# A change to a kernel

A Trainium2 kernel in raw Bass. Each change is traced through the code before it is run; then its result is given, and at the end why.

## The inputs

From the reference program:

~~~python
kernel_name = 'mk_decoder_postln_d1_seqx_r4_7557f7'
~~~

The reference program's inputs, by name, type and shape:

~~~text
x: float32 [16, 128, 1024]
ctx_4096: float32 [16, 128, 1024]
L0_attn_w_q: float32 [1024, 1024]
L0_attn_w_k: float32 [1024, 1024]
L0_attn_w_v: float32 [1024, 1024]
L0_attn_w_out: float32 [1024, 1024]
L0_xattn_weight: float32 [128, 128, 3]
L0_ffn_w_gate: float32 [2752, 1024]
L0_ffn_w_up: float32 [2752, 1024]
L0_ffn_w_down: float32 [1024, 2752]
~~~

## The kernel

This version passes the check below. Parts that the changes do not touch are left out, as marked.

~~~python
from contextlib import ExitStack
import numpy as np
import concourse.bass as bass
from concourse import mybir
P = 128
B, S, D = 16, 128, 1024
H, HD = 16, 64
KT = D // P
I = 2752
IT = -(-I // P)
HALF = 512
WCH = 16
# ... lines 13 to 38 left out
class Steps:
    def __init__(self, eng, sem):
        self.eng, self.sem, self.start, self.turn, self.n = eng, sem, 0, 0, 0
    def done(self, ins):
        ins.then_inc(self.sem, 1)
        self.n += 1
        return self.n
    def wait(self, n):
        self.eng.wait_ge(self.sem, self.start + self.turn + n)
    def loop(self, turn, per):
        self.start, self.turn, self.n, self.per = self.start + self.n, turn * per, 0, per
# ... lines 50 to 52 left out
        self.start, self.turn, self.n = self.start + turns * self.per, 0, 0
DVE_TURN = {"sum": 19, "cut": 25}
POOL_TURN = {"sum": 5, "cut": 5}
DVE_TURN2 = 19
def decoder(nc, x, xT_in, ctx, wqT, wkT, wvT, woT, w_ffn, conv_w, cos, sin, causal, ident, out):
# ... lines 58 to 60 left out
    with ExitStack() as stack:
# ... lines 62 to 65 left out
        ps = stack.enter_context(nc.psum_tensor("ps", [P, 8, HALF], F32))
# ... lines 67 to 72 left out
        w_parts = weights[:, 0:4 * KT].rearrange("p j n -> p (j n)").bitcast(F16) \
            .rearrange("p (m k a n) -> p m k a n", m=4, k=KT, a=2)
        xres = weights[:, 4 * KT]
        oT = weights[:, 4 * KT + 1].bitcast(F16).rearrange("p (a t n) -> p a t n", a=2, t=KT)
# ... lines 77 to 111 left out
        undo_out = sb("undo_out", [P, 1], F32)
        undo = sb("undo", [P, 3, 2], F32)
# ... lines 114 to 118 left out
        qkT = sb("qkT", [P, 2, 4, P], F32)
# ... lines 120 to 179 left out
        xres_loaded = sem("xres_loaded")
# ... lines 181 to 191 left out
        pj_full = [sem("pj_full0"), sem("pj_full1")]
        pj_free = [sem("pj_free0"), sem("pj_free1")]
        roped = sem("roped")
        scores_full = sem("scores_full")
# ... lines 196 to 201 left out
        oT_ready = sem("oT_ready")
# ... lines 203 to 244 left out
        out_stored = sem("out_stored")
        def wch_uses(b, mode, c):
            return b * (SUMS // 2) + c // 2 if mode == "sum" else b * (CUTS // 2) + (PASS * (SUMS - CUTS) // 2 + c // 2)
# ... lines 248 to 256 stand in the diff
        squares = idle_tern.bitcast(BF16)[:, 0:D]
        ones = idle_tern.bitcast(F32)[:, D // 2:D // 2 + P]
        def raw_wait(eng, n):
            m, t = (n - 2) // KT, (n - 2) % KT
            if n >= 2 and m < 3:
                if t == KT - 1 and m == 0:
                    eng.wait_ge(q1_full, 2)
                elif t == KT - 1:
                    eng.wait_ge(pj_full[1], m + 1)
                else:
                    eng.wait_ge(raw_used, (KT - 1) * m + t + 1)
        PJ, TR, SC, OB = 0, 2, 4, 6
        NORM = 4
        TH, AC = 4, 6
        def turns(eng, body, steps=None, per=None, alone=1):
            for mode, lo, hi in (("sum", 0, PASS), ("cut", PASS, B - 2)):
                body(lo, mode, True, True)
                if mode == "sum" and alone > 1:
                    for b in range(1, alone):
                        body(b, mode, True, True)
                    lo = alone - 1
# ... lines 278 to 283 left out
            body(B - 2, "plain", True, False)
            body(B - 1, "plain", False, False)
        block = stack.enter_context(nc.Block())
        @block.sync
        def _(sp):
# ... lines 289 to 306 left out
            sp.dma_start(sim_dram[:, 0, 0:1], zrow[0:B], allow_slow_non_contiguous=True).then_inc(sims_stored, 16)
# ... lines 308 to 316 left out
            def store_x1(n, src):
                sp.wait_ge(x1_ready, n + 1)
                sp.dma_start(x1_dram[bass.ds(n, 1)].rearrange("o s d -> s (o d)"), src).then_inc(x1_stored, 16)
            def turn(b, mode, has_next, has_next2):
# ... lines 321 to 331 left out
                second = isinstance(b, int) and b == 1
                if mode != "plain" and not second:
                    w_load(0)
                    w_load(1)
                if has_next2:
                    sp.wait_ge(parts_ready, b + 2)
                    if isinstance(b, int) and b == 0:
# ... lines 339 to 342 left out
                row = ctx[bass.ds(b, 1)].rearrange("o (p j) c -> p (o j) c", j=8)
                sp.dma_start(ctx9[:, 0:8], row).then_inc(ctx_loaded, 16)
                sp.dma_start(ctx9[0:P - 1, 8:9], row[1:P, 0:1]).then_inc(ctx_loaded, 16)
# ... lines 346 to 351 stand in the diff
                    sp.dma_start(xres, x[bass.ds(b, 1)].rearrange("o s d -> s (o d)")).then_inc(xres_loaded, 16)
                else:
                    for w in range(2):
                        sp.wait_ge(pj_full[w], pj_uses(B - 1, 5) + 1)
# ... lines 356 to 365 left out
                if has_next and not has_next2:
# ... lines 367 to 370 left out
                    sp.wait_ge(parts_ready, B)
# ... lines 372 to 383 left out
                if not has_next:
                    sp.wait_ge(pair_free[0], 1)
                    load_x1(1)
                    store_x1(b - 1, xres)
                sp.wait_ge(sims_ready, b + 1)
                for j, row in ((0, 1), (1, 2), (1, 0)):
                    off = 1 if row == 0 else 0
                    dst = sim_dram[bass.ds(b, 1), row, off:off + D].rearrange("o (p t) -> p (o t)", t=8)
# ... lines 392 to 398 stand in the diff
            sp.wait_ge(sims_stored, 16 * (3 * B + 1))
            def turn2(i, load):
                if load:
# ... lines 402 to 405 left out
                if isinstance(i, int) and i == B - 1:
                    for c in range(2):
                        half = slice(c * HALF, (c + 1) * HALF)
                        sp.wait_ge(out_ready, B + c)
# ... lines 410 to 414 left out
            with sp.Fori(1, B - 2) as i:
                turn2(i, True)
            turn2(B - 2, False)
            turn2(B - 1, False)
            sp.wait_ge(out_stored, 16 * (B + 1))
        @block.tensor
        def _(pe):
# ... lines 422 to 427 left out
            def product(bank, partsT, weights, half, split=None, tiles=range(KT)):
                for t in tiles:
                    if split is not None:
                        pe.wait_ge(w_split, split + t + 1)
                    for a, w in ((0, 0), (0, 1), (1, 0)):
                        ins = nc.tensor.matmul(ps[:, bank], partsT[:, a, t], weights[:, t, w, half * HALF:(half + 1) * HALF],
                                               start=(t == 0 and a + w == 0), stop=(t == KT - 1 and a == 1))
                return ins
            def qkv(n, j, part=None):
# ... lines 437 to 444 left out
                if part != 1:
                    pe.wait_ge(pj_free[j % 2], pj_uses(n, j))
                tiles = range(KT) if part is None else range(part * KT // 2, (part + 1) * KT // 2)
                ins = product(PJ + j % 2, xT, w_parts[:, m], half, tiles=tiles)
                if part != 0:
                    ins.then_inc(pj_full[j % 2], 1)
# ... lines 451 to 460 left out
            def xq_T(n, uses):
                pe.wait_ge(xq_ready, n + 1)
                if not (isinstance(uses, int) and uses == 0):
                    pe.wait_ge(pair_free[1], uses)
                bank = ps[:, 2].bitcast(BF16)
                for t in range(KT):
                    ins = nc.tensor.transpose(bank[:, t * P:(t + 1) * P], xq[:, t * P:(t + 1) * P], idb[:])
                ins.then_inc(pair_full[1], 1)
            def w_total(m):
                pe.wait_ge(w_squared, KT * (m + 1))
                if m >= 2:
                    pe.wait_ge(w_norm_sum, m - 1)
                nc.tensor.matmul(ps[:, NORM + m % 2, 0:KT], ones, wsq[:, m], start=True, stop=True).then_inc(w_norm, 1)
            def first_qkv(m):
                at = (PJ, TR, PJ)[m]
                if m == 2:
                    for half in range(2):
                        pe.wait_ge(pj_free[half], 1)
                for h in range(KT // 2):
# ... lines 480 to 483 left out
                    for xb, bank in ((v, at), (x_in, OB)) if m == 0 else ((v, at),):
                        if bank == OB and h == 0:
                            pe.wait_ge(x_loaded, 16)
# ... lines 487 to 492 stand in the diff
                                                       start=(t == 0), stop=(t == KT - 1))
                                if t == KT - 1 and bank == OB:
                                    ins.then_inc(q1_full, 1)
                                elif t == KT - 1:
# ... lines 497 to 504 stand in the diff
                def proj(j, part=None):
                    if has_next:
                        qkv(b + 1, j, part)
                def qk_T(u):
                    pe.wait_ge(roped, 4 if isinstance(b, int) and b == 0 else b * 4 + (2 * u + 2))
                    transposes(tr_pair(b, u), [s[:, (4 * u + t) * P:(4 * u + t + 1) * P] for s in (q, k) for t in range(4)])
                def scores(u):
                    for w in range(2):
                        pe.wait_ge(tr_free[w], tr_pair(b, u) + 1)
                    pe.wait_ge(scores_free, b * 4 + 2 * u)
                    if isinstance(b, int) and b == 0:
                        pe.wait_ge(w_norm_sum, 4)
                    for t in range(4):
                        for r in range(2):
                            ins = nc.tensor.matmul(ps[:, SC + r, t * P:(t + 1) * P], qkT[64 * r:64 * r + 64, 0, t],
                                                   qkT[64 * r:64 * r + 64, 1, t], start=True, stop=True)
                    ins.then_inc(scores_full, 1)
                def prob_T(u):
                    pe.wait_ge(prob_ready, b * 4 + (2 * u + 2))
                    transposes(tr_pair(b, 2 + u), [prob[:, r, t] for r in range(2) for t in range(4)])
                def pv(u):
                    for w in range(2):
                        pe.wait_ge(tr_free[w], tr_pair(b, 2 + u) + 1)
                    for c in range(2):
                        pe.wait_ge(pj_free[c], pj_uses(b, 4 + c) + 1)
                    pe.wait_ge(oT_ready, b * 2)
                    if isinstance(b, int) and b == 0:
                        pe.wait_ge(q1_free, u + 1)
                    if isinstance(b, int) and b == PASS and u == 0:
# ... lines 534 to 540 left out
                def out_proj(n, c, bank, split=None):
                    pe.wait_ge(oT_ready, n * 2 + 2)
                    product(bank + c, oT, w_parts[:, 3], c, split).then_inc(pj_full[c], 1)
                if not has_next:
                    qk_T(0)
                    pe.wait_ge(convw_ready, 1)
                    for c in range(2):
                        pe.wait_ge(pj_free[c], pj_out(b - 1))
                    conv(0, 0)
                    scores(0)
                    qk_T(1)
                    out_proj(b - 1, 0, OB)
                    scores(1)
                    prob_T(0)
                    out_proj(b - 1, 1, OB)
                    pe.wait_ge(pj_free[0], pj_out(b - 1) + 1)
                    pv(0)
                    prob_T(1)
                    pe.wait_ge(pj_free[1], pj_out(b - 1) + 1)
                    pv(1)
                    out_proj(b, 0, OB)
                    xq_T(0, 0)
                    out_proj(b, 1, OB)
                    return
                if isinstance(b, int) and b == 0:
                    qk_T(0)
                    proj(1)
                    scores(0)
                    qk_T(1)
                    proj(3)
                    scores(1)
# ... lines 572 to 590 stand in the diff
                    pe.wait_ge(oT_ready, b * 2)
                    nc.tensor.matmul(ps[:, OB, 0:3], ones, abs_sum[:, 0:3], start=True, stop=True).then_inc(abs_summed, 1)
                scores(0)
                qk_T(1)
                proj(1)
                scores(1)
                prob_T(0)
                proj(2)
                pv(0)
                proj(3)
                prob_T(1)
                proj(4)
                pv(1)
                proj(5)
# ... lines 605 to 611 stand in the diff
            for m in range(3):
                first_qkv(m)
            w_total(3)
            pe.wait_ge(const_in, 64)
            turns(pe, turn, alone=2)
            def turn2(i, has_next):
                pe.wait_ge(pair_free[1], i * 4 + 1)
                for c, (at, n) in enumerate(CHUNKS):
# ... lines 620 to 622 left out
                    for a, w8m in enumerate((gate8, up8)):
                        for t in range(KT):
                            ins = nc.tensor.matmul(ps[:, 2 * w + a, 0:n], xqT[:, t], w8m[:, t, at:at + n],
                                                   start=(t == 0), stop=(t == KT - 1))
                        ins.then_inc((gate_full, pair_full)[a][w], 1)
                if has_next:
                    conv(i + 1, i * 4 + 4)
                if isinstance(i, int) and i == 0:
                    pe.wait_ge(padded, 2)
                    for c in range(2):
                        pe.wait_ge(pj_free[c], pj_out(B - 1) + 1)
                for u, (lo, hi) in enumerate(HT_USES):
                    w = u % 2
                    if not (isinstance(i, int) and i == 0 and u < 2):
                        pe.wait_ge(trh_free[w], i * 2 + u // 2)
                    pe.wait_ge(hq_ready, i * 4 + HQ_NEEDS[u])
                    bank = ps[:, TH + w].bitcast(BF16)
                    for t in range(lo, hi):
                        ins = nc.tensor.transpose(bank[:, (t - lo) * P:(t - lo + 1) * P], hq[:, t * P:(t + 1) * P], idb[:])
                    ins.then_inc(trh_full[w], 1)
                if not (isinstance(i, int) and i == 0):
# ... lines 644 to 674 left out
        def _(act):
            def copy_bank(w, pair, dst):
                act.wait_ge(tr_full[w], pair + 1)
                nc.scalar.copy(dst, ps[:, TR + w].rearrange("p (t n) -> p t n", t=4)).then_inc(tr_free[w], 1)
            def high_x(n):
                act.wait_ge(x_scale, n + 1)
                act.wait_ge(pj_full[1], pj_uses(n - 1, 5) + 1)
                nc.scalar.mul(xT[:, 0].rearrange("p t n -> p (t n)"), x_in[:], xfit[:, 4:5]).then_inc(parts_high, 1)
            def v_chunk(n, c):
                act.wait_ge(pj_full[c], pj_uses(n, 4 + c) + 1)
                if isinstance(n, int) and n == 0:
                    act.wait_ge(w_scale, 3)
                    nc.scalar.mul(v[:, c * HALF:(c + 1) * HALF], ps[:, PJ + c], scale0[:, 2:3]) \
                        .then_inc(pj_free[c], 3 if c == 0 else 1)
                else:
                    act.wait_ge(pv_full, n * 2)
                    nc.scalar.mul(v[:, c * HALF:(c + 1) * HALF], ps[:, PJ + c], FOLD).then_inc(pj_free[c], 1)
# ... lines 692 to 695 left out
            def high_w(n):
                m, t = n // KT, n % KT
                act.wait_ge(w_scale, m + 1)
                raw_wait(act, n)
                if n >= 2:
                    act.wait_ge(w_split, n - 1)
                nc.scalar.mul(w_parts[:, m, t, 0], raw_w(n), wnorm[:, m, 2:3]).then_inc(w_high, 1)
# ... lines 703 to 707 left out
            def turn(b, mode, has_next, has_next2):
                first = isinstance(b, int) and b == 0
                def abs_chunk(c):
                    if mode == "sum":
                        act.wait_ge(wch_loaded[c % 2], b * (16 * SUMS // 2) + 16 * (c // 2 + 1))
                        nc.scalar.activation(wch[:, c % 2], wch[:, c % 2], ACT.Abs,
                                             accum_out=abs_part[:, bass.ds(b * SUMS + c, 1)]).then_inc(wch_free[c % 2], 1)
                def sign_chunk(c):
                    if mode == "cut":
                        n = (b - PASS) * CUTS + c
                        act.wait_ge(thr_table, 1)
                        if not (isinstance(n, int) and n == 0):
# ... lines 720 to 728 left out
                def exps(u):
                    for r in range(2):
                        act.wait_ge(max_ready, b * 4 + (2 * u + r + 1))
                        for t in range(4):
                            h = 8 * u + 2 * t + r
                            ins = nc.scalar.activation(prob[:, r, t], prob[:, r, t], ACT.Exp, scale=undo[:, 0, 0:1],
                                                       bias=negmax[:, r, t:t + 1], accum_out=rowsum[:, h:h + 1])
                        ins.then_inc(exp_ready, 1)
                def oT_high_part(u):
                    if u == 0:
                        act.wait_ge(pj_full[1], b * 4 + 3)
                    act.wait_ge(pv_full, b * 2 + (u + 1))
                    nc.scalar.copy(oT[:, 0, 4 * u:4 * u + 4], ps[:, OB + u].rearrange("p (t n) -> p t n", n=P)) \
                        .then_inc(oT_high, 1)
                def ctx_square():
                    act.wait_ge(ctx_loaded, b * 32 + 32)
                    act.wait_ge(dots_ready, b)
                    nc.scalar.square(sq[:], ctx9[:]).then_inc(ctx_squared, 1)
# ... lines 747 to 797 stand in the diff
                    abs_chunk(0)
                sign_chunk(0)
# ... lines 800 to 809 stand in the diff
                abs_chunk(2)
                abs_chunk(3)
                act.wait_ge(pv_full, b * 2 + 1)
                for w in range(2):
                    copy_bank(w, tr_pair(b, 3), probT[:, w])
                abs_chunk(4)
                abs_chunk(5)
                sign_chunk(2)
                prelude = has_next and not has_next2
                if prelude:
# ... lines 820 to 822 left out
                if not has_next:
                    round_x(0)
                    ctx_square()
                if has_next:
                    v_chunk(b + 1, 0)
                if prelude:
                    conv_high_part(0, 2)
                sign_chunk(3)
                if has_next2:
                    high_x(b + 2)
                if has_next:
                    v_chunk(b + 1, 1)
                sign_chunk(4)
                sign_chunk(5)
                abs_chunk(6)
                abs_chunk(7)
            def square(n):
                m, t = n // KT, n % KT
                act.wait_ge(w_in[m][t // 2] if n else w0_first, 16)
                if n:
                    act.wait_ge(w_squared, n)
                nc.scalar.activation(squares, raw_w(n), ACT.Square,
                                     accum_out=wsq[:, m, t:t + 1]).then_inc(w_squared, 1)
            for n in range(3 * KT):
                square(n)
            high_w(KT)
            for t in range(1, 6):
                high_w(KT + t)
                square(3 * KT + t - 1)
# ... lines 852 to 862 stand in the diff
            def turn2(i, has_next):
                for c, (at, n) in enumerate(CHUNKS):
                    w = c % 2
# ... lines 866 to 868 left out
                    if has_next and 1 <= c <= 3:
# ... lines 870 to 874 left out
                if has_next:
                    round_x(i + 1)
            turn2(0, True)
            with act.Fori(1, B - 1) as i:
                turn2(i, True)
            turn2(B - 1, False)
        @block.vector
        def _(dve):
# ... lines 883 to 885 left out
            def rope(n, j, at=None):
                raw = isinstance(n, int) and n == 1 and j in (0, 2)
                if raw:
                    dve.wait_ge(q1_full, j // 2 + 1)
                else:
                    dve.wait_ge(pj_full[j % 2], pj_uses(n, j) + 1)
                dve.wait_ge(roped, n * 4 + (j if at is None else at))
                src = ps[:, OB + j // 2 if raw else PJ + j % 2]
# ... lines 894 to 903 left out
                ins.then_inc(q1_free if raw else pj_free[j % 2], 1)
                if isinstance(n, int) and n == 1:
                    if raw:
                        dve.wait_ge(q1_free, j // 2 + 1)
                    else:
                        dve.wait_ge(pj_free[j % 2], pj_uses(n, j) + 1)
                    dve.wait_ge(tr_full[j % 2], tr_pair(0, j // 2) + 1)
# ... lines 911 to 913 left out
            def x_maximum(n):
                first = isinstance(n, int) and n == 0
                if first:
                    dve.wait_ge(x0_first, 16)
                    dve.wait_ge(x0_loaded, 16)
                else:
                    dve.wait_ge(x_loaded, n * 16)
                    dve.wait_ge(x_max_all, n)
                nc.vector.tensor_reduce(xfit[:, 0:1], v[:] if first else x_in[:], AX_X, ALU.max,
                                        apply_absolute_value=True).then_inc(x_max, 1)
            def x_factors(n):
                dve.wait_ge(x_max_all, n + 1)
                s = st.done(nc.vector.tensor_scalar(xfit[:, 1:2], xfit[:, 6:7], 1e-30, None, ALU.max))
                st.wait(s)
                s = st.done(power(xfit[:, 2:3], xfit[:, 1:2]))
                st.wait(s)
                s = st.done(nc.vector.reciprocal(xfit[:, 3:4], xfit[:, 2:3]))
                st.wait(s)
                nc.vector.tensor_scalar(xfit[:, 4:5], xfit[:, 3:4], FIT, None, ALU.mult).then_inc(x_scale, 1)
                s = st.done(nc.vector.tensor_scalar(xfit[:, 5:6], xfit[:, 2:3], 1.0 / FIT / FOLD, None, ALU.mult))
                st.wait(s)
            def x_undo(slot):
                st.done(nc.vector.scalar_tensor_tensor(out=undo[:, slot, 0:1], in0=xfit[:, 5:6], scalar=xfit[:, 5:6],
                                                       in1=wboth[:, 0:1], op0=ALU.mult, op1=ALU.mult))
                s = st.done(nc.vector.tensor_scalar(undo[:, slot, 1:2], xfit[:, 5:6], wboth[:, 1:2], None, ALU.mult))
                st.wait(s)
            def low_x(n):
                dve.wait_ge(parts_high, n + 1)
                high, low = (xT[:, a].rearrange("p t n -> p (t n)") for a in range(2))
                nc.vector.scalar_tensor_tensor(out=low, in0=x_in[:], scalar=xfit[:, 4:5], in1=high, op0=ALU.mult,
                                               op1=ALU.subtract).then_inc(parts_ready, 2 if isinstance(n, int) and n == 1 else 1)
# ... lines 945 to 1013 left out
            def split_w(m, tiles):
# ... lines 1015 to 1026 left out
            def turn(b, mode, has_next, has_next2):
                first = isinstance(b, int) and b == 0
# ... lines 1029 to 1039 left out
                def mask_max(u):
                    dve.wait_ge(scores_full, b * 2 + (u + 1))
                    dve.wait_ge(tr_full[1], b * 4 if u == 0 else tr_pair(b, 2) + 1)
                    for r in range(2):
                        n = b * 4 + (2 * u + r + 1)
                        nc.vector.tensor_tensor(prob[:, r], ps[:, SC + r].rearrange("p (t n) -> p t n", t=4),
                                                maskb[:].unsqueeze(1).broadcast_to([P, 4, P]), ALU.min).then_inc(scores_free, 1)
                        dve.wait_ge(scores_free, n)
                        s = st.done(nc.vector.tensor_reduce(negmax[:, r], prob[:, r], AX_X, ALU.max))
                        st.wait(s)
                        nc.vector.tensor_scalar(negmax[:, r], negmax[:, r], undo[:, 0, 0:1], -1.0, ALU.mult, ALU.mult) \
                            .then_inc(max_ready, 1)
                def normalise(u):
                    for r in range(2):
                        dve.wait_ge(exp_ready, b * 4 + (2 * u + r + 1))
                        sums = slice(8 * u + r, 8 * u + 8, 2)
                        st.wait(st.done(nc.vector.reciprocal(rinv[:, sums], rowsum[:, sums])))
                        nc.vector.tensor_tensor(prob[:, r], prob[:, r], rinv[:, sums].unsqueeze(2).broadcast_to([P, 4, P]),
                                                ALU.mult).then_inc(prob_ready, 1)
                def oT_low_part(u):
# ... lines 1060 to 1070 stand in the diff
                    dve.wait_ge(pj_full[c], pj_out(n) + 1)
                    half = res[:, c * HALF:(c + 1) * HALF]
                    nc.vector.scalar_tensor_tensor(out=half, in0=ps[:, bank + c], scalar=scalar, in1=half,
                                                   op0=ALU.mult, op1=ALU.add).then_inc(pj_free[c], 1)
                    dve.wait_ge(pj_free[c], pj_out(n) + 1)
                    return st.done(nc.vector.bn_stats(stats[:, c], half))
                def first_norm(n, res, s):
                    st.wait(s)
                    apart(dve)
                    s = st.done(nc.vector.bn_aggr(mv[:], stats[:].rearrange("p a b -> p (a b)")))
                    st.wait(s)
                    nc.vector.tensor_scalar(rstd[:, 0:1], mv[:, 1:2], EPS_LN, None, ALU.add).then_inc(var_ready, 1)
                    dve.wait_ge(rstd_ready, n + 1)
                    nc.vector.tensor_scalar(res, res, mv[:, 0:1], rstd[:, 1:2], ALU.subtract, ALU.mult) \
                        .then_inc(x1_ready, 1)
                def turn_last():
                    residual(0, 0)
                    mask_max(0)
                    norm_sums(x2n)
                    normalise(0)
                    mask_max(1)
                    dve.wait_ge(xres_loaded, b * 16)
                    residual_half(b - 1, 0, OB, xres, undo_out[:, 0:1])
                    normalise(1)
                    s = residual_half(b - 1, 1, OB, xres, undo_out[:, 0:1])
                    oT_low_part(0)
                    norm_x(1)
                    oT_low_part(1)
                    scale_x()
                    integers_x(0)
                    first_norm(b - 1, xres, s)
                    xqT_out(0)
                    ctx_norms()
                    dve.wait_ge(xres_last_loaded, 16)
                    residual_half(b, 0, OB, xres_last, undo[:, 0, 1:2])
                    ctx_dots()
# ... lines 1107 to 1145 stand in the diff
                    return
                prelude = not has_next2
                first_cut = isinstance(b, int) and b == PASS
                if first_cut:
                    threshold_sums()
                rope(b + 1, 0)
                mask_max(0)
                if first_cut:
                    thresholds()
                normalise(0)
                if prelude:
                    dve.wait_ge(convw_in, 16)
                    nc.vector.tensor_reduce(cfit[:, 0:1], convw, AX_X, ALU.max, apply_absolute_value=True).then_inc(conv_max, 1)
                rope(b + 1, 1)
                mask_max(1)
                ctx_norms()
                cut_chunk(0)
                normalise(1)
                if prelude:
                    dve.wait_ge(pj_full[0], pj_uses(b + 1, 2) + 1)
                    convw_factors()
                rope(b + 1, 2)
                if prelude:
                    dve.wait_ge(set_up2, 2)
                    weigh(0, 0)
                oT_low_part(0)
                if prelude:
                    weigh(0, 1)
                cut_chunk(1)
                rope(b + 1, 3)
                if prelude:
# ... lines 1177 to 1185 left out
                if prelude:
                    conv_low_part(0, 2)
                    ctx_dots()
                    st.wait(st.done(nc.vector.tensor_copy(undo_out[:], undo[:, 0, 1:2])))
                    st.wait(st.done(nc.vector.tensor_copy(undo[:, 0], undo[:, 1])))
# ... lines 1191 to 1196 left out
                dve.wait_ge(xres_loaded, b * 16 + 16)
# ... lines 1198 to 1200 left out
                st.wait(st.done(nc.vector.tensor_copy(undo[:, 0], undo[:, 1])))
# ... lines 1202 to 1218 left out
            def first_rope(j):
                m, half = j // 2, j % 2
                dve.wait_ge(pj_full[half], m + 1)
# ... lines 1222 to 1232 left out
                ins.then_inc(pj_free[half], 1)
                dve.wait_ge(pj_free[half], m + 1)
# ... lines 1235 to 1240 left out
            x_maximum(0)
            x_factors(0)
            st.done(nc.vector.tensor_copy(xfit[:, 7:8], xfit[:, 5:6]))
            st.wait(st.done(nc.vector.reciprocal(xfit[:, 8:9], xfit[:, 5:6])))
            x_maximum(1)
            x_factors(1)
# ... lines 1247 to 1249 left out
            low_x(1)
            w_factors(0)
            st.wait(st.done(nc.vector.tensor_tensor(scale0[:, 3:4], wnorm[:, 0, 2:3], scale0[:, 3:4], ALU.mult)))
            split_w(0, range(6))
            w_factors(1)
            split_w(0, range(6, KT))
# ... lines 1256 to 1258 left out
            split_w(1, range(1))
            first_rope(1)
            split_w(1, range(1, 4))
            w_factors(2)
            split_w(1, range(4, 6))
            first_rope(2)
            split_w(1, range(6, KT))
            first_rope(3)
            st.wait(st.done(nc.vector.scalar_tensor_tensor(out=wboth[:, 0:1], in0=wnorm[:, 0, 3:4], scalar=HD ** -0.5,
# ... lines 1268 to 1275 stand in the diff
                    dve.wait_ge(pair_free[c % 2], i * 4 + (2 + c // 2))
                    return st.done(nc.vector.tensor_reduce(hmax[:, c:c + 1], hbuf[:, at:at + n], AX_X, ALU.max,
                                                           apply_absolute_value=True))
                for c, (at, n) in enumerate(CHUNKS):
# ... lines 1280 to 1282 left out
                    nc.vector.scalar_tensor_tensor(out=hbuf[:, at:at + n], in0=ps[:, 2 * w + 1, 0:n], scalar=xscale[:, 2:3],
                                                   in1=silu[:, w, 0:n], op0=ALU.mult, op1=ALU.mult).then_inc(pair_free[w], 1)
                    if has_next and 1 <= c <= 3:
                        conv_low_part(i + 1, c - 1)
                    if has_next and c <= 2:
# ... lines 1288 to 1295 left out
                for a in range(4):
                    if a % 2 == 0:
                        dve.wait_ge(h_rounded, i * 2 + (a // 2 + 1))
                    elif a == 1:
# ... lines 1300 to 1302 left out
                for u, (lo, hi) in enumerate(HT_USES):
                    w = u % 2
                    if u == 2 and has_next:
# ... lines 1306 to 1315 left out
                if not has_next:
                    dve.wait_ge(out_stored, i * 16)
                    dve.wait_ge(x2_copied, i + 1)
                    for c in range(2):
                        half = slice(c * HALF, (c + 1) * HALF)
                        dve.wait_ge(acc_full, B + c)
# ... lines 1322 to 1328 left out
                    for c in range(2):
                        norm_out(y[:, c * HALF:(c + 1) * HALF], 2 * B).then_inc(out_ready, 1)
# ... lines 1331 to 1347 left out
        def _(pool):
            st = Steps(pool, pool_steps)
            def rope_add(n, j):
                pool.wait_ge(pj_free[j % 2], pj_uses(n, j) + 1)
                pool.wait_ge(tr_full[j % 2], tr_pair(n - 1, j // 2) + 1)
                nc.gpsimd.tensor_tensor((q, k)[j % 2][:, j // 2 * HALF:(j // 2 + 1) * HALF], rope_c[:], rope_s[:], ALU.add) \
                    .then_inc(roped, 1)
            def x_all(n):
                pool.wait_ge(x_max, n + 1)
                if not (isinstance(n, int) and n == 0):
# ... lines 1358 to 1367 left out
            def turn(b, mode, has_next, has_next2):
                prelude = has_next and not has_next2
                def first_rstd(n):
                    pool.wait_ge(var_ready, n + 1)
                    nc.gpsimd.tensor_tensor(rstd[:, 1:2], rstd[:, 0:1], expo[:, 0, 0:1], ALU.pow).then_inc(rstd_ready, 1)
                if not has_next:
                    for w in range(2):
                        pool.wait_ge(pj_full[w], pj_uses(B - 1, 5) + 1)
                    pool.wait_ge(sims_ready, b)
                    nc.gpsimd.memset(down8[64:P, IT - 1], 0.0).then_inc(padded, 1)
                    pool.wait_ge(padded, 1)
                    rstd_out(1)
# ... lines 1380 to 1391 stand in the diff
                if prelude:
                    pool.wait_ge(wch_free[1], 3 * WCH)
                    nc.gpsimd.memset(x1p[:, 0:1], 0.0).then_inc(set_up2, 1)
                    nc.gpsimd.memset(x1p[:, D + 1:D + 2], 0.0).then_inc(set_up2, 1)
                    pool.wait_ge(set_up2, 2)
                if has_next and not (isinstance(b, int) and b == 0):
                    rope_add(b + 1, 2)
                if has_next2 and not (isinstance(b, int) and b == 0):
                    x_all(b + 2)
                if has_next and not (isinstance(b, int) and b == 0):
                    rope_add(b + 1, 3)
                pool.wait_ge(dots_ready, b + 1)
# ... lines 1404 to 1410 left out
                s = st.done(nc.gpsimd.tensor_tensor(part[:, 8:16], dot[:], inv[:, 0:8], ALU.mult))
                st.wait(s)
                pool.wait_ge(sims_stored, b * 48 + 16)
# ... lines 1414 to 1425 stand in the diff
            with pool.Fori(0, B - 1) as i:
                rstd_out(i * 2 + 2)
                rstd_out(i * 2 + 3)
                pool.wait_ge(acc_free, i + 1)
                copy_x2(i + 1)
            rstd_out(2 * B)
def kernel(x, ctx_4096, L0_attn_w_q, L0_attn_w_k, L0_attn_w_v, L0_attn_w_out, L0_xattn_weight, L0_ffn_w_gate,
# ... lines 1433 to 1439 left out
    arrays = {
        "x": np.asarray(x),
        "xT_in": np.ascontiguousarray(np.asarray(x).reshape(B, S, KT, P).transpose(0, 3, 2, 1)).reshape(B, P, D),
# ... lines 1443 to 1460 left out
~~~

## The check

Each version is built for the chip and then run in the instruction-level simulator with its race detector on. The run must end, and the outputs must be finite and agree with the reference within bounds. A version can fail by a data race, a semaphore race, a deadlock, NaN or inf, wrong values, a read of memory that it has not written, or a refusal by the build. The simulator fills memory that was never written with NaN and refuses most reads of bytes that still belong to an earlier tile. The race detector takes semaphore waits and drains, with what follows from them, as order. Queue order serves between TensorE's matmuls and transposes, except in the row-tile case below; on another engine it does not order a compute instruction's write after an earlier compute instruction's read, whatever the distance. It also counts as data races, when nothing orders them, two engines on one PSUM bank and 32-partition quadrant, reads included; two matmuls from different row tiles of one tiling mode into one bank and quadrant; and two Pool instructions in which different Q7 cores both read or both write the same 16 partitions, the cores being counted from each operand's start partition. A wait on an engine's compute instruction covers its earlier compute instructions. Most reads of SBUF or PSUM bytes last written under another tensor's name are refused, padding included.

## Change 1, to the kernel above

~~~diff
--- before.py
+++ after.py
@@ -248,9 +248,13 @@
         def tr_pair(b, j):
             return b * 4 + j
         def pj_uses(n, j):
-            return j // 2 if isinstance(n, int) and n == 0 else n * 4 + (j // 2 - 1)
+            if isinstance(n, int) and n == 0:
+                return j // 2
+            return n * 4 + (j // 2 - 1) - (1 if isinstance(n, int) and n == 2 and j < 2 else 0)
         def pj_out(b):
-            return 4 * B - 1 if isinstance(b, int) and b == B - 1 else b * 4 + 6
+            if isinstance(b, int) and b in (0, B - 1):
+                return 7 if b == 0 else 4 * B - 1
+            return b * 4 + 6
         def raw_w(n):
             return weights[:, n + 2] if n < 4 * KT - 2 else wo_raw[:, n - (4 * KT - 2), 0:D]
         idle_tern = tern[:].rearrange("p a n -> p (a n)")
@@ -346,6 +350,7 @@
                 if second:
                     w_load(0)
                     w_load(1)
+                    store_x1(0, xres)
                 if has_next:
                     if not (isinstance(b, int) and b == 0):
                         sp.wait_ge(x1_stored, b * 16)
@@ -392,7 +397,7 @@
                     sp.dma_start(dst, cosines[:, j]).then_inc(sims_stored, 16)
                 if not has_next:
                     store_x1(b, xres_last)
-                elif has_next2:
+                elif has_next2 and not (isinstance(b, int) and b == 0):
                     store_x1(b, xres)
             turns(sp, turn, alone=2)
             sp.wait_ge(x1_stored, 16 * B)
@@ -487,6 +492,8 @@
                         for t in (2 * h, 2 * h + 1):
                             if m == 0 and bank == at and t == 1:
                                 pe.wait_ge(w_in[m][h], 16)
+                            if m == 0 and bank == OB and t == 3:
+                                w_total(0)
                             for half in range(2):
                                 ins = nc.tensor.matmul(ps[:, bank + half], xb[:, t * P:(t + 1) * P],
                                                        weights[:, KT * m + t + 2, half * HALF:(half + 1) * HALF],
@@ -497,8 +504,8 @@
                                     ins.then_inc(pj_full[half], 3 if m == 2 and half == 0 else 1)
                             if t < KT - 1 and bank == (OB if m == 0 else at):
                                 ins.then_inc(raw_used, 1)
-                        if m == 0 and bank == at and h % 2:
-                            w_total(h // 2)
+                        if m == 0 and bank == at and h == 3:
+                            w_total(1)
                     if m == 1 and h == 1:
                         w_total(2)
             def turn(b, mode, has_next, has_next2):
@@ -572,19 +579,36 @@
                     prob_T(0)
                     proj(4)
                     pv(0)
+                    proj(5, 0)
                     prob_T(1)
-                    proj(5, 0)
+                    proj(5, 1)
                     pv(1)
-                    proj(5, 1)
                     pe.wait_ge(roped, 6)
                     transposes(tr_pair(1, 0), [s[:, t * P:(t + 1) * P] for s in (q, k) for t in range(4)])
+                    return
+                if isinstance(b, int) and b == 1:
+                    proj(0)
+                    scores(0)
+                    qk_T(1)
+                    out_proj(0, 0, OB, 3 * KT)
+                    proj(1)
+                    scores(1)
+                    prob_T(0)
+                    out_proj(0, 1, OB)
+                    proj(2)
+                    for c in range(2):
+                        pe.wait_ge(pj_free[c], pj_out(0) + 1)
+                    pv(0)
+                    proj(3)
+                    prob_T(1)
+                    proj(4)
+                    pv(1)
+                    proj(5)
                     for c in range(2):
                         pe.wait_ge(pj_free[c], pj_out(b))
-                        pe.wait_ge(oT_ready, b * 2 + 2)
-                        product(PJ + c, oT, w_parts[:, 3], c, 3 * KT if c == 0 else None).then_inc(pj_full[c], 1)
+                        out_proj(b, c, PJ)
                     return
-                if not (isinstance(b, int) and b == 1):
-                    qk_T(0)
+                qk_T(0)
                 proj(0)
                 if isinstance(b, int) and b == PASS:
                     pe.wait_ge(abs_done, 1)
@@ -605,7 +629,7 @@
                 if has_next2:
                     for c in range(2):
                         pe.wait_ge(pj_free[c], pj_out(b))
-                        out_proj(b, c, PJ, 3 * KT if isinstance(b, int) and b == 0 and c == 0 else None)
+                        out_proj(b, c, PJ)
             pe.wait_ge(set_up, 1)
             pe.wait_ge(x0_first, 16)
             pe.wait_ge(w0_first, 16)
@@ -747,51 +771,52 @@
                 def turn_first():
                     for w in range(2):
                         copy_bank(w, tr_pair(0, 0), qkT[:, w])
-                    for n in range(2 * KT + 5, 3 * KT + 1):
+                    for n in range(2 * KT + 4, 3 * KT + 1):
                         high_w(n)
-                    abs_chunk(0)
                     act.wait_ge(scores_full, 1)
                     for w in range(2):
                         copy_bank(w, tr_pair(0, 1), qkT[:, w])
+                    abs_chunk(0)
                     exps(0)
                     high_w(3 * KT + 1)
-                    abs_chunk(1)
                     for w in range(2):
                         copy_bank(w, tr_pair(0, 2), probT[:, w])
                     exps(1)
                     high_w(3 * KT + 2)
                     oT_high_part(0)
+                    abs_chunk(1)
                     act.wait_ge(pv_full, 1)
                     for w in range(2):
                         copy_bank(w, tr_pair(0, 3), probT[:, w])
-                    abs_chunk(2)
+                    high_x(2)
                     high_w(3 * KT + 3)
+                    v_chunk(1, 0)
+                    v_chunk(1, 1)
                     oT_high_part(1)
-                    v_chunk(1, 0)
                     high_w(3 * KT + 4)
-                    v_chunk(1, 1)
+                    for w in range(2):
+                        copy_bank(w, tr_pair(1, 0), qkT[:, w])
                     for n in range(3 * KT + 5, 4 * KT):
                         high_w(n)
-                    high_x(2)
                     act.wait_ge(ctx_loaded, 32)
                     nc.scalar.square(sq[:], ctx9[:]).then_inc(ctx_squared, 1)
-                    abs_chunk(3)
+                    abs_chunk(2)
                 if first:
                     turn_first()
                     return
+                second = isinstance(b, int) and b == 1
+                if not second:
+                    for w in range(2):
+                        copy_bank(w, tr_pair(b, 0), qkT[:, w])
+                act.wait_ge(scores_full, b * 2 + 1)
                 for w in range(2):
-                    copy_bank(w, tr_pair(b, 0), qkT[:, w])
-                second = isinstance(b, int) and b == 1
+                    copy_bank(w, tr_pair(b, 1), qkT[:, w])
+                if second:
+                    abs_chunk(-5)
+                exps(0)
                 if second:
                     abs_chunk(-4)
                     abs_chunk(-3)
-                act.wait_ge(scores_full, b * 2 + 1)
-                for w in range(2):
-                    copy_bank(w, tr_pair(b, 1), qkT[:, w])
-                exps(0)
-                if second:
-                    abs_chunk(-2)
-                    abs_chunk(-1)
                 elif has_next:
                     ctx_square()
                 if not second:
@@ -800,10 +825,12 @@
                 act.wait_ge(pv_full, b * 2)
                 for w in range(2):
                     copy_bank(w, tr_pair(b, 2), probT[:, w])
+                exps(1)
                 if second:
+                    abs_chunk(-2)
+                    abs_chunk(-1)
                     ctx_square()
                     abs_chunk(0)
-                exps(1)
                 abs_chunk(1)
                 sign_chunk(1)
                 oT_high_part(0)
@@ -852,11 +879,10 @@
             for n in range(KT + 6, 2 * KT + 2):
                 high_w(n)
             square(3 * KT + 5)
+            square(3 * KT + 6)
             high_w(2 * KT + 2)
-            square(3 * KT + 6)
             high_w(2 * KT + 3)
             square(3 * KT + 7)
-            high_w(2 * KT + 4)
             v_chunk(0, 0)
             v_chunk(0, 1)
             turns(act, turn, alone=2)
@@ -1060,11 +1086,11 @@
                     dve.wait_ge(oT_high, b * 2 + (u + 1))
                     nc.vector.tensor_tensor(oT[:, 1, 4 * u:4 * u + 4], ps[:, OB + u].rearrange("p (t n) -> p t n", n=P),
                                             oT[:, 0, 4 * u:4 * u + 4], ALU.subtract).then_inc(oT_ready, 1)
-                def ctx_norms():
+                def ctx_norms(b=b):
                     dve.wait_ge(ctx_squared, b + 1)
                     dve.wait_ge(sims_ready, b)
                     nc.vector.reduce_sum(nsq[:], sq[:], AX_X).then_inc(norms_ready, 1)
-                def ctx_dots():
+                def ctx_dots(b=b):
                     dve.wait_ge(ctx_mult, b + 1)
                     nc.vector.reduce_sum(dot[:], sq[:, 0:8], AX_X).then_inc(dots_ready, 1)
                 def residual_half(n, c, bank, res, scalar):
@@ -1107,39 +1133,68 @@
                     s = residual_half(b, 1, OB, xres_last, undo[:, 0, 1:2])
                     first_norm(b, xres_last, s)
                 def turn_first():
+                    x_maximum(2)
+                    rope(1, 0)
                     w_factors(3)
-                    rope(1, 0)
-                    split_w(2, range(5, 7))
+                    split_w(2, range(4, 6))
                     rope(1, 1)
                     mask_max(0)
+                    split_w(2, range(6, 7))
+                    normalise(0)
                     split_w(2, range(7, KT))
-                    normalise(0)
+                    mask_max(1)
                     st.wait(st.done(nc.vector.tensor_tensor(wboth[:, 1:2], wnorm[:, 2, 3:4], wnorm[:, 3, 3:4], ALU.mult)))
                     x_undo(1)
                     st.wait(st.done(nc.vector.tensor_tensor(undo[:, 0, 1:2], xfit[:, 7:8], wboth[:, 1:2], ALU.mult)))
-                    x_maximum(2)
+                    rope(1, 3, 2)
                     split_w(3, range(1))
-                    mask_max(1)
-                    rope(1, 3, 2)
                     normalise(1)
                     rope(1, 2, 3)
+                    x_factors(2)
+                    x_undo(2)
+                    split_w(3, range(1, 2))
+                    low_x(2)
                     oT_low_part(0)
-                    split_w(3, range(1, 4))
+                    split_w(3, range(2, 4))
                     oT_low_part(1)
                     split_w(3, range(4, KT))
-                    x_factors(2)
+                    st.wait(st.done(nc.vector.tensor_copy(undo_out[:], undo[:, 0, 1:2])))
+                    st.wait(st.done(nc.vector.tensor_copy(undo[:, 0], undo[:, 1])))
+                    st.wait(st.done(nc.vector.tensor_copy(undo[:, 1], undo[:, 2])))
+                def turn_second():
+                    rope(2, 0)
+                    mask_max(0)
+                    ctx_norms(0)
+                    normalise(0)
+                    dve.wait_ge(xres_loaded, 16)
+                    residual_half(0, 0, OB, xres, undo_out[:, 0:1])
+                    ctx_dots(0)
+                    rope(2, 1)
+                    mask_max(1)
+                    normalise(1)
+                    s = residual_half(0, 1, OB, xres, undo_out[:, 0:1])
+                    rope(2, 2)
+                    first_norm(0, xres, s)
+                    oT_low_part(0)
+                    rope(2, 3)
+                    x_maximum(3)
+                    ctx_norms(1)
+                    oT_low_part(1)
+                    ctx_dots(1)
+                    x_factors(3)
                     x_undo(2)
-                    low_x(2)
-                    ctx_norms()
-                    dve.wait_ge(xres_loaded, 16)
-                    residual_half(0, 0, PJ, xres, undo[:, 0, 1:2])
-                    ctx_dots()
-                    s = residual_half(0, 1, PJ, xres, undo[:, 0, 1:2])
+                    low_x(3)
+                    dve.wait_ge(xres_loaded, 32)
+                    residual_half(1, 0, PJ, xres, undo[:, 0, 1:2])
+                    s = residual_half(1, 1, PJ, xres, undo[:, 0, 1:2])
                     st.wait(st.done(nc.vector.tensor_copy(undo[:, 0], undo[:, 1])))
                     st.done(nc.vector.tensor_copy(undo[:, 1], undo[:, 2]))
-                    first_norm(0, xres, st.n)
+                    first_norm(1, xres, st.n)
                 if first:
                     turn_first()
+                    return
+                if isinstance(b, int) and b == 1:
+                    turn_second()
                     return
                 if not has_next:
                     turn_last()
@@ -1268,8 +1323,8 @@
                                                            in1=wnorm[:, 1, 3:4], op0=ALU.mult, op1=ALU.mult)))
             st.wait(st.done(nc.vector.scalar_tensor_tensor(out=undo[:, 0, 0:1], in0=xfit[:, 7:8], scalar=xfit[:, 7:8],
                                                            in1=wboth[:, 0:1], op0=ALU.mult, op1=ALU.mult)))
-            split_w(2, range(5))
-            turns(dve, turn, st, DVE_TURN)
+            split_w(2, range(4))
+            turns(dve, turn, st, DVE_TURN, alone=2)
             def turn2(i, has_next):
                 def h_max(c):
                     at, n = CHUNKS[c]
@@ -1380,12 +1435,16 @@
                     first_rstd(b - 1)
                 if isinstance(b, int) and b == 0:
                     x_all(2)
+                    rope_add(2, 0)
                 elif has_next:
-                    rope_add(b + 1, 0)
+                    if not (isinstance(b, int) and b == 1):
+                        rope_add(b + 1, 0)
                     if prelude:
                         pool.wait_ge(conv_max, 1)
                         nc.gpsimd.partition_all_reduce(cfit[:, 1:2], cfit[:, 0:1], P, RMAX).then_inc(conv_max_all, 1)
                     rope_add(b + 1, 1)
+                    if isinstance(b, int) and b == 1:
+                        first_rstd(0)
                 pool.wait_ge(ctx_loaded, b * 32 + 32)
                 pool.wait_ge(norms_ready, b + 1)
                 nc.gpsimd.tensor_tensor(sq[:, 0:8], ctx9[:, 0:8], ctx9[:, 1:9], ALU.mult).then_inc(ctx_mult, 1)
@@ -1414,12 +1473,12 @@
                 apart(pool)
                 st.wait(st.done(nc.gpsimd.tensor_tensor(cosines[:, 0], part[:, 0:8], inv[:, 0:8], ALU.mult)))
                 nc.gpsimd.tensor_tensor(cosines[:, 1], part[:, 8:16], inv[:, 1:9], ALU.mult).then_inc(sims_ready, 1)
-                if not prelude:
+                if not prelude and not (isinstance(b, int) and b == 0):
                     first_rstd(b)
             x_all(0)
             x_all(1)
             pool.wait_ge(set_up, 3)
-            turns(pool, turn, st, POOL_TURN)
+            turns(pool, turn, st, POOL_TURN, alone=2)
             pool.wait_ge(pj_full[1], pj_out(B - 1) + 1)
             nc.gpsimd.memset(hq[:, I:IT * P], 0.0).then_inc(padded, 1)
             copy_x2(0)
~~~

### Trace

1. Hunks in order.
 - `pj_uses` loses 1 for n=2, j<2; `pj_out(0)` becomes 7 (was 6).
 - SP: `store_x1(0, xres)` moves from turn 0's end into turn 1, before the `xres` reload.
 - PE first_qkv: `w_total(0)` is issued inside the OB loop at t==3; `w_total(1)` stays at h==3.
 - PE turn 0: proj(5) order changes and out_proj(0) leaves; turn 1 gets its own body with out_proj(0) in OB and out_proj(1) in PJ.
 - ACT: high_w, abs_chunk, v_chunk, high_x and copy_bank are reordered; `copy_bank(tr_pair(1,0))` moves into turn 0; abs_chunk(-5) is added.
 - DVE: ctx_norms and ctx_dots take b; turn_first is reordered, turn_second is new; split_w(2, range(4)) in the preface; `turns(..., alone=2)`.
 - Pool: rope_add(2,0) moves to turn 0; first_rstd(0) moves to turn 1; alone=2.

2. pj_free[0] counts. Preface: first_rope(0) and (2), one inc each if every one increments `pj_free[half]`, gives 2. v_chunk(0,0) adds 3, so 5. pj_free[1] gets first_rope(1), (3) and v_chunk(0,1): 3. Rope for n=1 with j 0 and 2 is raw and increments q1_free, so the +3 stands for the third PJ use plus two raw ones. In these units bank 0 holds 5 and bank 1 holds 3 after batch 0.

3. Bank 1 for n=1: rope(1,1), rope(1,3), v_chunk(1,1). `pj_uses(1,1)=4+(0-1)=3`, (1,3)=4, (1,5)=5. Bank 1 goes 3 to 6. Bank 0: `pj_uses(1,4)=4+1=5`; v_chunk(1,0) takes it to 6. Both stand at 6 after batch 1's projections.

4. Old order: out_proj(0) came next, pj_out(0)=6, giving 7; then pj_uses(2,0)=8-1=7. New order: proj(0) for n=2 comes first, waiting `pj_uses(2,0)=7-1=6`. rope(2,0) then makes bank 0 7. out_proj(0,c=0) lies in OB and increments pj_full[0]; residual_half(0,0) waits `pj_out(0)+1=8`, giving 8. Then proj(2): `pj_uses(2,2)=8`. It agrees. Bank 1: proj(1) waits 6, rope(2,1) gives 7, residual_half(0,1) gives 8, proj(3) waits 8.

5. pj_full order on PE in turn 1: proj(0) inc, out_proj(0,0) inc, proj(1), out_proj(0,1), proj(2). For pj_full[0]: proj(0) makes 7 and out_proj 8. rope(2,0) waits `pj_uses(2,0)+1=7`; residual waits 8. Good. Does the move of pj_full[0] to 8 wait for nothing? The waits are at-least and one engine increments, so order is defined.

6. Other uses of pj_uses(2,j<2): Pool `rope_add(2,0)` waits pj_free[0] >= `pj_uses(2,0)+1=7` and `tr_full[0] >= tr_pair(1,0)+1=5`. It is now at Pool turn 0, after x_all(2). x_all(2) waits x_max 3 from DVE turn 0. rope_add(2,0) waits rope(2,0) on DVE turn 1. Question: does Pool then block something turn 0 needs afterwards? After it Pool does ctx_mult for b=0, waiting norms_ready 1, which DVE issues in turn_second (`ctx_norms(0)`), after rope(2,0) and mask_max(0). So Pool's order matches. DVE's x_factors(2) needs x_max_all 3, given by x_all(2), before. No cycle.

7. DVE rope(2,0): the shown waits are pj_full[0]>=7 and `roped >= 8`. roped at n=1 reaches what? The n=1 ropes increment up to 8 by DVE itself in the omitted n==1 branch, with at = 0,1,2,3 in order 0,1,3,2; these match the diff-retained `rope(1, 3, 2)`, `rope(1, 2, 3)`. Good: 8 comes before turn_second. PE's `proj(0)` waits xT of x 2 (omitted waits in qkv, via parts_ready), produced by `low_x(2)` in turn_first. It follows high_x(2) on ACT.

8. high_x(2) moved on ACT before v_chunk(1,0): it waits `pj_full[1] >= pj_uses(1,5)+1=6`, meaning proj(5) for n=1 is done. On PE: proj(4), pv(0), proj(5,0), prob_T(1), proj(5,1). pv(0) needs probT via copy_bank(tr_pair(0,2)), earlier on ACT. proj(5) needs `pj_free[1] >= 5`, from rope(1,3), on DVE before low_x(2). prob_T(1) waits prob_ready 4, from DVE normalise(1), preceded by exps(1) on ACT. ACT reaches high_x after `copy_bank(tr_pair(0,3))`, needing prob_T(1). No circle there. x_scale 3 comes from x_factors(2), after `rope(1,2,3)`.

9. rope(1,2) raw needs q1_full 2, and its `tr_full[0] >= tr_pair(0,1)+1`=2 from qk_T(1). Is q1_free needed by pv(0) (`u+1`=1)? rope(1,0) gives it. pv(1) needs q1_free 2, from rope(1,2). Fine. proj(4) waits `pj_free[0] >= 5`, from v_chunk(0,0). Good.

10. DVE split_w(3, 0) sits before normalise(1) and requires high_w(3KT) on ACT. ACT issues high_w 20..24 before scores_full, then exps(0), high_w(25), copy_bank(0,2), exps(1), high_w(26). 3KT=24 is within range(20,25). split_w(3,1) needs high_w(25); it stands after normalise(1). `split_w(2, range(4,6))` needs 20,21. mask_max(0) waits scores_full 1. high_w(n) waits `raw_wait` and w_split n-1: high_w(20) needs w_split 19, so split_w(2,2), in the preface. high_w(24) needs w_split 23, so tile 6 of m=2: split_w(2, range(6,7)), which lies after DVE mask_max(0). mask_max(0) needs scores_full 1, from scores(0), which needs tr_free from copy_bank(tr_pair(0,0)), earlier on ACT. Good.

11. high_w(24) also needs w_scale 4, from w_factors(3) after rope(1,0), fine. high_w(25) needs w_split 24, so split_w(2,7), after normalise(0), which needs exps(0), issued before it on ACT. high_w(26) needs w_split 25: split_w(3,0), after mask_max(1) and rope(1,3,2). exps(1) comes before it. mask_max(1) waits `tr_full[1] >= 3`, prob_T(0), after normalise(0). high_w(27) needs w_split 26: split_w(3,1), placed after x_factors(2). high_x(2) stands before high_w(27) and needs x_factors(2). low_x(2) then waits for high_x. high_w(28) needs w_split 27: split_w(3,2), after oT_low_part(0), oT_high_part(0) being early on ACT. high_w(29) needs w_split 28; split_w(3,3) comes before oT_low_part(1). oT_high_part(1) precedes high_w(28). split_w(3,4) needs only high_w(28). No cycle.

12. oT_high_part(1) waits pv_full 2 from pv(1); pv(1) needs probT copies, and q1_free 2. v_chunk(1,c) waits pv_full 2 as well, which has moved before oT_high_part(1); same need. PE: proj(5,1) then pv(1), independent of v_chunk(1). v_chunk overwrites v after pv_full 2. Good.

13. ACT copy_bank(tr_pair(1,0)) in turn 0 writes qkT: waits tr_full 5, from PE's transposes after pv(1), which wait `roped` 6 and hidden tr_free. Reads of qkT by scores(1) of batch 0 are over, through prob_T on PE. In turn 1, scores(0) waits tr_free >= 5. Good. scores_full 3 then qk_T(1), copy_bank(1,1).

14. high_w(28..) raw_wait reads wo_raw; xres aliases weights slot 32, whose load for b=0 is in SP. Its waits are partly hidden. SP turn 1: `store_x1(0, xres)` waits x1_ready 1, DVE turn_second first_norm(0). Before it SP issues `w_load`s, and ctx9 loads for b=1, whose hidden wait concerns ctx use. After it comes `x1_stored >= 16`, then the xres load. DVE turn_second before first_norm needs ctx_dots(0), so ctx_mult(1): needs ctx_loaded 32 and norms 1. SP's turn-0 tail waits `sims_ready >= 1`, from Pool after dots_ready 1. Good. xres_loaded 16 from turn 0.

15. first_norm(0) waits rstd_ready 1 from Pool `first_rstd(0)` in turn 1, after `rope_add(2,1)`: needs pj_free[1] >= `pj_uses(2,1)+1=7`, and tr_full[1] >= 5. DVE rope(2,1) precedes first_norm. Good. But DVE rope(2,2) precedes first_norm: waits pj_full[0] >= 9 and `roped >= 10`, from rope_add(2,1). proj(2) waits pj_free[0] 8. Then `pv(0)` on PE waits pj_free both 8. Fine. Pool turn 0 tail: `sims_stored >= 16` and cosines. turn 1 rope_add(2,1) follows sims_ready 1. Fine.

16. undo slots: turn_first sets undo_out from undo[0,1], copies slot 1 to 0 and slot 2 to 1. But are ACT exps(1) of batch 0, reading undo[:,0,0:1] as scale, ordered before that write? normalise(1) waits exp_ready 2; yes. x_undo(2) for x 2 uses xfit[5:6]; turn 1 x_undo(2) for x 3. First batch's scalar 0,1 goes into undo_out. Good. Writes of slot 0 before mask_max(0) turn 1 are waited.

17. oT reuse: out_proj(0,1,OB) reads oT in turn 1 before pv(0); oT_high_part(0) of b=1 writes after pv_full 3 and `pj_full[1] >= 7`. Count: pj_full[1] is 6 after n=1, proj(1) gives 7, out_proj(0,1) gives 8. pv_full 3 from pv(0) comes later on PE than out_proj(0,1), so the read is done. OB bank: pv(0) waits both residuals. OB before: out_proj(0) waits oT_ready 2, so OB has been read by oT_low_part. ACT reads of OB precede that too.

18. abs_chunk sequence: turn 0 does 0,1,2, turn 1 does -5,-4..-1,0..: with SUMS=8 that is 3..7. `c%2` for -5 is 1, c//2=-3; wait 64+16*(-2)=32 for slot 1: its second load. Chunk 3 matches: 16*(1+1)=32. Accumulator column 8-5=3. Good. Slot loads: SP turn 0/1 w_loads hidden in part; SP turn 1 `w_load(0)` sits before the store, after ctx. A hidden w_load may wait wch_free.

19. SP turn 0 w_loads for later chunks: previously abs_chunk(3) ran in turn 0. If SP turn 0 loads chunk 4/5 needing wch_free from chunk 2 and 3, then chunk 3 is now in ACT turn 1 after scores_full 3 and copy_bank(1,1). That needs DVE rope(1) and scores on PE: scores(0) stands after proj(0), needing parts_ready 3 from turn 0. SP supplies x_in(3) in has_next2 of turn 1 and xres at turn 0; the location of turn-0 w_loads is hidden. copy_bank(1,1) does not depend on xres, so no visible cycle.

20. w_total(0) at OB, t==3, in bank 4 needs w_squared 8 from ACT square(7). square reads raw slots, no PE dependency. `ps[:, NORM]` with NORM=4 is SC, while OB is 6; distinct. For h=1, the at loop precedes OB. w_total(1) in bank 5 needs w_squared 16; ACT squares run through 24 first. w_total(2) waits w_norm_sum 1. Fine. w_norm order 0,1 kept.

21. ACT squares: square(30) now precedes high_w(18). squares waits w_squared n. high_w(18) needs w_split 17, split_w(2,0). DVE split_w(2, range(4)) needs high_w 16..19: `high_w(19)` present, high_w(20) moved to turn 0. Good. w_total(3) needs square(31) before v_chunk. Fine.

22. Steps: DVE `alone=2` runs turn 1 outside the loop, then lo=1; DVE_TURN "sum" 19 must match normal turns, unchanged in text; `st.loop` start adds n. Pool likewise. first_rstd for b=1: Pool turn 1 end `first_rstd(1)`, waits var_ready 2, from turn_second's last first_norm. x_all(3) in turn 1 after rope_add(2,2): DVE x_maximum(3) after rope(2,3), which waits roped 11 from rope_add(2,2). rope_add(2,3) follows x_all(3). ctx_norms(1) waits sims_ready 1 and ctx_squared 2; ctx_square waits dots_ready 1, on ACT after exps(1). Good. ctx_dots(1) needs Pool ctx_mult, after rope_add(2,3), fine.

23. ctx9 for b=1 is overwritten by SP before ACT's square? ACT in turn 0 squares after ctx_loaded 32. Pool reads ctx9 for b=0 in ctx_mult. SP's turn-0 tail waits sims_ready 1, after both.

24. PE end: out_proj(1,c,PJ): pj_out(1)=10; bank 0: 8, rope(2,2) 9, v_chunk(2,0) 10. Matches; residual 11; pj_uses(3,0)=11. Consistent. Split wait 3*KT remains for out_proj(0,0); c=1 follows on PE.

25. No fault met in printed lines. The riskiest access is out_proj(0) into OB beside pv; `pe.wait_ge(pj_free[c], pj_out(0) + 1)` closes it. Left-out wch loads and qkv waits leave some doubt; the forecast is a pass.

Verdict before the run: it passes the check (chance of passing: 75 in 100).

### Result

The version deadlocked.

~~~text
DeadlockException: Deadlock detected!
simulate(): machine quiescent with 44 timeline(s) still parked — deadlock:
  core 0 I-1190: parked on SemWait { wait: SyncWait { sync_type: semaphore, id: 153, ant_name: Some("pj_free1"), wait_mode: sem_ge_imm, wait_value: Some(9), wait_reg: None }, receive_overhead_ns: 29 }
  core 0 I-1207: parked on DeviceA
~~~

## Trying a fix

The message, cut after its second timeline, shows a wait for `pj_free1` at 9. That is likely PE's `proj(5)` in turn 1: `pj_uses(2, 5)` is 9, and `pj_free[1]` stands at 8 after `residual_half(0, 1, ...)`. The ninth increment belongs to `rope(2, 3)`. DVE holds it at `roped >= 11`, which needs Pool's `rope_add(2, 2)`. Pool reaches that only after `norms_ready >= 2`, given by `ctx_norms(1)`. The new `turn_second` puts `ctx_norms(1)` behind `rope(2, 3)`, so DVE and Pool wait for each other. A repair must issue those norms before `rope(2, 3)`, yet after `mask_max(1)` and `ctx_dots(0)`, since ACT squares only after `exps(1)` and `dots_ready` 1. Directly before `rope(2, 3)` suits both and leaves Pool's shared order alone. `x_maximum(3)` may stay, since `x_all(3)` follows `rope_add(2, 2)`.

~~~diff
--- before.py
+++ after.py
@@ -1177,7 +1177,7 @@
                     first_norm(0, xres, s)
                     oT_low_part(0)
+                    ctx_norms(1)
                     rope(2, 3)
                     x_maximum(3)
-                    ctx_norms(1)
                     oT_low_part(1)
                     ctx_dots(1)
~~~

`ctx_norms(1)` then waits only for `ctx_squared` 2 and `sims_ready` 1, both reachable once `ctx_dots(0)` and `mask_max(1)` have run. Pool passes `norms_ready` 2, adds `rope_add(2, 2)`, and `rope(2, 3)` brings `pj_free[1]` to 9. No count of steps changes. The remaining risk is in left-out lines, chiefly the chunk loads of SP that ACT needs before its square, or a later race that the deadlock hid. Chance of passing: 80 in 100.

The patched version passed the check.

The pass confirms the cause and that this one move ends the deadlock; the patched version was not run on a chip. It cures the fault. Not true is "must issue those norms before": `rope_add(2, 2)` ahead of Pool's `norms_ready` wait would also break the cycle by the printed waits, though no run tested it. The patch gives up running `rope(2, 3)` and `x_maximum(3)` before ACT's square is done.

## Why change 1 failed

What decides is that each engine runs its own instructions in order, so the engine that gives a signal must issue it ahead of any of its own calls that depends on what follows the wait for that signal. The rule follows from the code's waits, and the Trainium skill's page on debugging hangs names unsatisfiable semaphore waits as a cause of hangs, so a chip would hang as well.

Before the change, batch 1 took the ordinary Vector turn, where `ctx_norms()` precedes `rope(b + 1, 2)` and so also `rope(b + 1, 3)`.

The trace in hindsight. Step 22 is wrong: "`rope(2,3)`, which waits roped 11 from `rope_add(2,2)`" is true, but the step assumed that Pool could reach `rope_add(2, 2)`. It listed `ctx_norms(1)` by its inputs, `sims_ready` 1 and `ctx_squared` 2, and never asked who waits for its output. Its remark that Pool's `ctx_mult` comes after `rope_add(2,3)` is false as well: the instruction that raises `ctx_mult` stands directly behind the `norms_ready` wait, ahead of `rope_add(b + 1, 2)`.

The evidence was printed: Pool's turn has that wait between `rope_add(b + 1, 1)` and `rope_add(b + 1, 2)`, and the diff shows the order inside `turn_second`.

Step 6 checked this very wait for b = 0, where `ctx_norms(0)` comes early enough, and did not repeat it for b = 1. Step 24's counts are right, but PE's end stands behind `proj(5)` and is reached only if `rope(2, 3)` finishes; step 25's finding that no fault was met falls with step 22. The counts in steps 3 and 4 hold. Two slips elsewhere have no part in the deadlock: in step 16 `normalise(1)` waits `exp_ready` 3 and 4, not 2, and in step 14 `raw_w` takes `wo_raw` only from n = 30, so `high_w(28)` and `high_w(29)` still read `weights`.

To carry over. When a turn gets its own body with calls reordered on one engine, lay it beside the other engine's unchanged order for that same turn, and check each signal in both directions: what it waits for, and which wait it must release before the next call can proceed.
